# A change to a kernel

A Trainium2 kernel in raw Bass. Each change is traced through the code before it is run; then its result is given, and at the end why.

## The inputs

From the reference program:

~~~python
kernel_name = 'mk_conv_attn_hybrid_d2_conv_nchw256_r4_ddac19'
~~~

The reference program's inputs, by name, type and shape:

~~~text
x: float32 [4, 64, 56, 56]
L0_conv_w1c: float32 [32, 64]
L0_conv_b1c: float32 [32]
L0_conv_w2c: float32 [32, 64]
L0_conv_b2c: float32 [32]
L0_conv_w3c: float32 [64, 64]
L0_conv_b3c: float32 [64]
L0_conv_bn1_g: float32 [32]
L0_conv_bn1_b: float32 [32]
L0_conv_bn1_m: float32 [32]
L0_conv_bn1_v: float32 [32]
L0_conv_cw1: float32 [32, 32]
L0_conv_bn2_g: float32 [32]
L0_conv_bn2_b: float32 [32]
L0_conv_bn2_m: float32 [32]
L0_conv_bn2_v: float32 [32]
L0_conv_cw2: float32 [8, 32]
L0_conv_cw2_b: float32 [8]
L1_attn_att_w: float32 [192]
L1_attn_z_w: float32 [64, 128]
L1_attn_z_b: float32 [64]
L1_attn_r_w: float32 [64, 128]
L1_attn_r_b: float32 [64]
L1_attn_f_w: float32 [64, 128]
L1_attn_f_b: float32 [64]
L1_ffn_Wg: float32 [64, 8]
L1_ffn_bg: float32 [8]
L1_ffn_W1: float32 [8, 64, 256]
L1_ffn_b1: float32 [8, 256]
L1_ffn_W2: float32 [8, 256, 64]
L1_ffn_b2: float32 [8, 64]
~~~

## The kernel

This version passes the check below. Parts that the changes do not touch are left out, as marked.

~~~python
from contextlib import ExitStack
import numpy as np
import concourse.bass as bass
from concourse import mybir
F32 = mybir.dt.float32
F16 = mybir.dt.float16
ALU = mybir.AluOpType
ACT = mybir.ActivationFunctionType
AX = mybir.AxisListType
B, C, H, W = 4, 64, 56, 56
PIX = H * W
PAIRS = B // 2
K, PAD = 7, 3
# ... lines 14 to 17 left out
ROWS = 8
CH = ROWS * W
NCH = H // ROWS
STEPS = 2 * K
# ... lines 22 to 25 left out
BANK = 512
EPS = 1e-5
# ... lines 28 to 30 left out
    at, out = 0, {}
# ... lines 32 to 35 left out
CONV_COLS, CONV_N = columns([
# ... lines 37 to 42 left out
def conv_prepare(nc, x, consts, tok_c, cst, tok, x1, x2p, x3st, x3_dram, x3_sent):
    with ExitStack() as ctx:
        def sb(name, shape, dt=F32):
            return ctx.enter_context(nc.sbuf_tensor(name, shape, dt))
        def sem(name):
            return ctx.enter_context(nc.semaphore(name))
# ... lines 49 to 54 left out
        var = sb("cp_var", [128, PAIRS])
        rstd = sb("cp_rstd", [128, PAIRS])
# ... lines 57 to 60 left out
        psx = ctx.enter_context(nc.psum_tensor("cp_psx", [128, 2, 4, BANK], F32))
# ... lines 62 to 80 left out
        def mat(name, i=0, n=128):
            a = CONV_COLS[name][0] + i * n
            return cst[:, a:a + n]
        with nc.Block() as block:
# ... lines 85 to 106 left out
                def link(ins):
                    n[0] += 1
                    ins.then_inc(dve, 1)
                    v.wait_ge(dve, n[0])
                v.wait_ge(c_in, 16)
                v.tensor_copy(half[:, 0:1], vec("mhalf"))
                v.tensor_copy(half[:, 1:2], vec("mhalf"))
# ... lines 114 to 161 left out
            def _(act):
# ... lines 163 to 165 left out
                for k in range(NCH):
                    act.wait_ge(conv_done, k + 1)
                    ps = psx[:, k % 2, :, 0:CH]
                    rows = slice(PAD + k * ROWS, PAD + (k + 1) * ROWS)
# ... lines 170 to 200 left out
def conv_main(nc, x, cst, front, win, x3_dram, x3_sent, conv_out, tres_in, last_in):
    with ExitStack() as ctx:
        def sb(name, shape, dt=F32):
            return ctx.enter_context(nc.sbuf_tensor(name, shape, dt))
        def psum(name, shape):
            return ctx.enter_context(nc.psum_tensor(name, shape, F32))
        def sem(name):
            return ctx.enter_context(nc.semaphore(name))
# ... lines 209 to 212 left out
        hid = sb("cm_hid", [128, 2, B, CH])
# ... lines 214 to 250 left out
        LAST = STEPS - 1
# ... lines 252 to 254 left out
        def mat(name, n=128):
            a = CONV_COLS[name][0]
            return cst[:, a:a + n]
# ... lines 258 to 267 left out
        tres, xa = tokens_of_front(front), second_window(win)
        with nc.Block() as block:
# ... lines 270 to 382 left out
            def _(act):
# ... lines 384 to 394 left out
                def logits(s):
                    act.wait_ge(logit_done, s + 1)
                    act.activation(lg[:, s % RING, :], ps_lg[:, 0:CH], ACT.Identity,
                                   bias=lane_bias(s)).then_inc(logit_out, 1)
# ... lines 399 to 425 left out
                def widened(c):
# ... lines 427 to 429 left out
                    act.copy(rden[:, :], ps_lg[:, 0:CH]).then_inc(wide_out, 1)
# ... lines 431 to 450 left out
            def _(pe):
                def hidden(s):
# ... lines 453 to 456 left out
                    for q in range(n):
                        for b in range(B):
                            rows = slice(32 * b, 32 * b + 32)
# ... lines 460 to 463 left out
                def logits(s):
# ... lines 465 to 476 left out
                def rotate(c, turn):
                    pe.wait_ge(run_done, min(N, (c + 1) * STEPS + turn))
# ... lines 479 to 516 left out
TT = 128
NT = -(-PIX // TT)
LAST = PIX - (NT - 1) * TT
GROUP = 4
NG = -(-NT // GROUP)
E, HID = 8, 256
HT = E * HID // 128
EP = E // 2
# ... lines 525 to 531 stand in the diff
TVEC = {n: i for i, n in enumerate(["keep", "one", "wa", "wb", "wc", "bz", "br", "bf"])}
def tokens_of_front(front):
    return front[:, 0:PAIRS * PIX].rearrange("p (t n) -> p t n", t=PAIRS)
def second_window(win):
    return win[:, 1, :, :].rearrange("p s n -> p (s n)")[:, 0:PAIRS * PIX].rearrange("p (t n) -> p t n", t=PAIRS)
def columns_of(k):
    return slice(k * CH, (k + 1) * CH) if isinstance(k, int) else bass.ds(k * CH, CH)
def tile_tokens(n):
    return TT if n < NT - 1 else LAST
def group_tiles(g):
    return range(GROUP * g, min(NT, GROUP * (g + 1)))
def attention(nc, tok, tres, xa, xhat, xT, xs, vh, vl, wa, attn, tres_in, last_in, t1_dram, in_t, rden_dram):
    with ExitStack() as ctx:
        def sb(name, shape, dt=F32):
            return ctx.enter_context(nc.sbuf_tensor(name, shape, dt))
        def psum(name, shape):
            return ctx.enter_context(nc.psum_tensor(name, shape, F32))
        def sem(name):
            return ctx.enter_context(nc.semaphore(name))
# ... lines 551 to 555 left out
        DP, DN = 16, CH // 16
# ... lines 557 to 566 left out
        den = sb("at_den", [DP, DN])
        mean = sb("at_mean", [128, PAIRS, 2 * NT])
        var = sb("at_var", [128, PAIRS, 2 * NT])
        rstd = sb("at_rstd", [128, PAIRS, 2 * NT])
        mhalf = sb("at_mhalf", [128, 2 * NT])
        flat = attn[:, :, :].rearrange("p b n -> p (b n)")
        sq = [flat[:, t * NT * 128:(t + 1) * NT * 128].rearrange("p (n c) -> p n c", c=128) for t in range(PAIRS)]
# ... lines 574 to 584 left out
        turned_out = sem("at_turned_out")
        centred = sem("at_centred")
        squared = sem("at_squared")
        var_done = sem("at_var_done")
        mhalf_set = sem("at_mhalf_set")
        rstd_done = sem("at_rstd_done")
        normed = sem("at_normed")
        back = sem("at_back")
        back_out = sem("at_back_out")
# ... lines 594 to 597 left out
        spread = [sem(f"at_spread{t}") for t in range(PAIRS)]
# ... lines 599 to 618 left out
        def mat(name, i=0, n=128):
            a = TOK_COLS[name][0] + i * n
            return tok[:, a:a + n]
# ... lines 622 to 624 left out
        def tiles(s):
# ... lines 626 to 640 left out
        def back_bank(t, g):
            return ps_a if (t * NG + g) % 2 else ps_m[:, RB - 1, :]
        def first_bank(k):
            return ps_s[:, k % 4 // 2, k % 2, 0:CH]
        with nc.Block() as block:
# ... lines 646 to 695 left out
            def _(pe):
                def turn(t, g):
                    if t * NG + g >= 2:
                        pe.wait_ge(turned_out, t * NG + g - 1)
                    for n in group_tiles(g):
                        w = tile_tokens(n)
                        ins = pe.transpose(ps_m[0:w, (t * NG + g) % 2, (n % GROUP) * 128:(n % GROUP) * 128 + 128],
                                           tres[:, t, n * TT:n * TT + w], mat("ident"))
                    ins.then_inc(turned, 1)
                def turn_back(t, g):
                    if t * NG + g >= 2:
                        pe.wait_ge(back_out, t * NG + g - 1)
                    for n in group_tiles(g):
                        w = tile_tokens(n)
                        ins = pe.transpose(back_bank(t, g)[:, (n % GROUP) * TT:(n % GROUP) * TT + w],
                                           xT[0:w, t, n, :], mat("ident")[0:w, 0:w])
                    ins.then_inc(back, 1)
# ... lines 713 to 813 left out
            def _(act):
# ... lines 815 to 840 left out
                def turn_out(t, g):
                    tiles = group_tiles(g)
                    w = tile_tokens(tiles[-1])
                    act.wait_ge(turned, t * NG + g + 1)
                    act.copy(xT[0:w, t, tiles[0]:tiles[-1] + 1, :].rearrange("p n c -> p (n c)"),
                             ps_m[0:w, (t * NG + g) % 2, 0:128 * len(tiles)]).then_inc(turned_out, 1)
                def square(t):
                    act.wait_ge(centred, t + 1)
                    act.activation(sq[t], xT[:, t, :, :], ACT.Square).then_inc(squared, 1)
                def turn_back_out(t, g):
                    tiles = group_tiles(g)
                    n = sum(tile_tokens(a) for a in tiles)
                    act.wait_ge(back, t * NG + g + 1)
                    act.copy(xhat[:, t, tiles[0] * TT:tiles[0] * TT + n],
                             back_bank(t, g)[:, 0:n]).then_inc(back_out, 1)
                def first_half(t):
                    act.wait_ge(back_out, (t + 1) * NG)
                    act.activation(hi[t], xhat[:, t, :], ACT.Identity, bias=vec("one"),
                                   scale=vec("keep")).then_inc(hi_done, 1)
# ... lines 860 to 875 left out
            def _(v):
                n = [0]
                def link(ins):
                    n[0] += 1
                    ins.then_inc(chain, 1)
                    v.wait_ge(chain, n[0])
# ... lines 882 to 886 left out
                def rows(t):
                    return xT[:, t, :, :].rearrange("p n (i c) -> p (n i) c", i=2)
                def add(t):
# ... lines 890 to 894 left out
                def means(t):
                    v.wait_ge(turned_out, NG * (t + 1))
                    link(v.tensor_reduce(mean[:, t, :], rows(t), AX.X, ALU.add))
                    link(v.tensor_scalar(mean[:, t, :], mean[:, t, :], 1.0 / C, None, ALU.mult))
                def centre(t):
                    v.tensor_tensor(rows(t), rows(t), mean[:, t, :].unsqueeze(2).broadcast_to([128, 2 * NT, C]),
                                    ALU.subtract).then_inc(centred, 1)
                def variance(t):
                    v.wait_ge(squared, t + 1)
                    link(v.tensor_reduce(var[:, t, :], sq[t].rearrange("p n (i c) -> p (n i) c", i=2), AX.X, ALU.add))
                    v.tensor_scalar(var[:, t, :], var[:, t, :], 1.0 / C, EPS, ALU.mult, ALU.add).then_inc(var_done, 1)
                def normalize(t):
                    v.wait_ge(rstd_done, t + 1)
                    v.tensor_tensor(rows(t), rows(t), rstd[:, t, :].unsqueeze(2).broadcast_to([128, 2 * NT, C]),
                                    ALU.mult).then_inc(normed, 1)
                def second_half(t):
                    v.wait_ge(hi_done, t + 1)
                    v.scalar_tensor_tensor(out=lo[t], in0=xhat[:, t, :], scalar=vec("keep"), in1=hi[t],
                                           op0=ALU.mult, op1=ALU.subtract).then_inc(split, 1)
# ... lines 914 to 926 left out
                        ins = v.tensor_scalar(proj[part, i, 64 * d:64 * d + 64], mat("drop")[part, 0:64],
                                              vec("wc")[part], None, ALU.mult)
# ... lines 929 to 931 left out
                    v.tensor_copy(proj[part, i, 63:64], vec("wa")[part])
# ... lines 933 to 953 left out
                def invert(n):
                    v.wait_ge(gathered, (n + 1) * 32)
                    v.tensor_tensor(den[:, :], halves[:, 0, :], halves[:, 1, :], ALU.add).then_inc(den_summed, 1)
                    v.wait_ge(den_summed, n + 1)
                    v.reciprocal(den[:, :], den[:, :]).then_inc(inverted, 1)
                def multiply(m, k, n):
                    v.wait_ge(rden_in, (n + 1) * 16)
                    v.tensor_tensor(attn[:, m, columns_of(k)], attn[:, m, columns_of(k)], rden[:, :],
                                    ALU.mult).then_inc(divided, 1)
                def body(b, q, i, par):
                    step = (b, q) if isinstance(q, int) else None
                    for e in range(RO):
                        if b < B:
                            v.wait_ge(rough_done, i * RO + e + 1)
                            v.tensor_reduce(mpart[:, e // NCH, e % NCH:e % NCH + 1], ps_m[0:NORM, e % RB, 0:CH],
                                            AX.X, ALU.max).then_inc(rough_max, 1)
# ... lines 970 to 975 left out
                    if b < B:
                        v.wait_ge(rough_max, i * RO + RO)
                        v.tensor_reduce(mtop[:, :], mpart[:, :, :], AX.X, ALU.max).then_inc(top_done, 1)
# ... lines 979 to 991 left out
def gates_and_experts(nc, tok, ffn_c, wa, xhat, xT, attn, tres, in_t, t1_dram, out):
    with ExitStack() as ctx:
        def sb(name, shape, dt=F32):
            return ctx.enter_context(nc.sbuf_tensor(name, shape, dt))
        def sem(name):
            return ctx.enter_context(nc.semaphore(name))
        R = NT * 2
        NHB = 8
# ... lines 1000 to 1011 stand in the diff
        lg = sb("ge_lg", [128, R, E])
        eq = sb("ge_eq", [128, R, E])
        one1 = sb("ge_one1", [128, R, E])
        best = sb("ge_best", [128, 4, R])
        hid = sb("ge_hid", [128, NHB, CH])
        wide = sb("ge_wide", [128, CH])
        part = sb("ge_part", [128, EP, CH])
        total = sb("ge_total", [128, 2, CH])
        spread16 = sb("ge_spread16", [128, 2 * EP * 128], F16)
        ps = ctx.enter_context(nc.psum_tensor("ge_ps", [128, 8, BANK], F32))
        g3 = hid[:, 0:6, :].rearrange("p (g j) n -> p g j n", j=3)
        own = [attn[:, 2 * t:2 * t + 2, :].rearrange("p b n -> p (b n)") for t in range(PAIRS)]
        sq = [own[t][:, 0:NT * 128].rearrange("p (n c) -> p n c", c=128) for t in range(PAIRS)]
        own16 = [own[t].bitcast(F16).rearrange("p (b n) -> p b n", b=4) for t in range(PAIRS)]
# ... lines 1026 to 1035 stand in the diff
        used = sem("ge_used")
        dve = sem("ge_dve")
        wt_zero = sem("ge_wt_zero")
        cast = sem("ge_cast")
# ... lines 1040 to 1047 stand in the diff
        back = sem("ge_back")
        back_out = sem("ge_back_out")
        hi_done = sem("ge_hi_done")
        split = sem("ge_split")
# ... lines 1052 to 1058 left out
        w_out = sem("ge_w_out")
# ... lines 1060 to 1069 left out
        def mat(name, i=0, n=128):
            cols, tile = (FFN_COLS, ffn) if name in FFN_COLS else (TOK_COLS, tok)
            a = cols[name][0] + i * n
            return tile[:, a:a + n]
# ... lines 1074 to 1081 stand in the diff
        def order(ep):
            return [((2 * ep + a) * 2 + h, a, h) for h in range(2) for a in range(2)]
        def units(eng, body):
            for k in range(NCH):
# ... lines 1086 to 1092 left out
        with nc.Block() as block:
            @block.sync
            def _(sp):
                sp.dma_start(ffn[:, :], ffn_c).then_inc(ffn_in, 16)
                sp.dma_start(tres[:, 1, :], t1_dram[1]).then_inc(in_t[1], 16)
# ... lines 1098 to 1103 left out
                def body(b, k, u, before):
                    sp.wait_ge(res_done, u + 1)
                    i = b % 2
                    sp.dma_start(bass.AP(tensor=out.tensor, offset=b * C * PIX + k * CH, ap=[[PIX, C], [1, CH]]),
                                 tres[64 * i:64 * i + 64, b // 2, columns_of(k)]).then_inc(sent, 16)
# ... lines 1109 to 1111 left out
            def _(pe):
                def gate(t, k, j):
                    n = (t * NCH + k) * 3 + j
                    at = columns_of(k)
# ... lines 1116 to 1120 left out
                    for i in range(2):
                        ins = pe.matmul(ps[64 * i:64 * i + 64, n % 4, 0:CH], wa[:, j * C:(j + 1) * C],
                                        attn[:, 2 * t + i, at], start=False, stop=True, tile_position=(0, 64 * i))
                    ins.then_inc(gate_done, 1)
                def turn(t, g):
                    at, n = tokens_of(g)
                    pe.wait_ge(used, t * NCH + min(NCH, -(-(at + n) // CH)))
                    if g >= 2:
                        pe.wait_ge(turned_out, t * NG + g - 1)
                    elif t > 0:
# ... lines 1131 to 1146 stand in the diff
                    pe.wait_ge(back_out, (t + 1) * NG)
                    for n in range(NT):
                        w = tile_tokens(n)
                        ins = pe.matmul(ps_n[0:w, 1, 16 * n:16 * n + 16], xhat[:, t, n * TT:n * TT + w],
                                        mat("wg", 0, 2 * E), start=True, stop=True)
                    ins.then_inc(logits_done, 1)
                def turn_weights(t, g):
                    pe.wait_ge(w_done, t + 1)
                    if g >= 2:
                        pe.wait_ge(w_out, t * NG + g - 1)
                    for n in group_tiles(g):
                        w = tile_tokens(n)
                        ins = pe.transpose(ps_n[0:16, g % 2, n % GROUP * TT:n % GROUP * TT + w],
# ... lines 1160 to 1188 stand in the diff
                def outer(j, u, before):
                    ep = j // HP2
                    n, a, h = order(ep)[j % HP2]
                    if j % HP2 == 0 and (before or ep >= 2):
                        pe.wait_ge(part_done, u * EP + ep - 1)
                    pe.wait_ge(gelu_done, u * HT + j + 1)
                    ins = pe.matmul(ps_o[64 * a:64 * a + 64, ep % 2, 0:CH], mat("w2", n, C), hid[:, j % NHB, :],
# ... lines 1196 to 1198 left out
                def weights(b, k, u, ep):
                    if ep >= 1 or not (isinstance(u, int) and u == 0):
                        pe.wait_ge(wide_out, u * EP + ep)
                    s = (b % 2) * EP + ep
                    pe.matmul(ps_w[:, 0:CH], spread16[:, s * 128:(s + 1) * 128], wt[:, b // 2, columns_of(k)],
                              start=True, stop=True).then_inc(wide_done, 1)
# ... lines 1205 to 1224 stand in the diff
                            hidden(j)
                        if first % HP2 == 0 and first > 0:
                            weights(b, k, u, first // HP2 - 1)
                        elif first == 0 and before:
                            weights(*before, u - 1, EP - 1)
                        for j in group:
                            if j >= HP2:
                                outer(j - HP2, u, before)
                            elif before:
# ... lines 1234 to 1240 stand in the diff
                    i = b % 2
                    pe.wait_ge(sum_done, u * 3 + 3)
                    pe.matmul(ps_t[64 * i:64 * i + 64, 0:CH], mat("fold", 0, C), total[:, 1, :], start=True,
                              stop=True, tile_position=(0, 64 * i)).then_inc(total_done, 1)
                pe.wait_ge(cast, 2)
                pe.wait_ge(w1l_done, 1)
                pe.wait_ge(tanh_done, 3 * NB)
# ... lines 1248 to 1253 left out
            def _(act):
                def tanh(t, k, j):
                    g = t * NCH + k
                    act.wait_ge(gate_done, 3 * g + j + 1)
                    if j == 0 and g >= 2:
                        act.wait_ge(used, g - 1)
                    act.activation(g3[:, g % 2, j, :], ps[:, (3 * g + j) % 4, 0:CH], ACT.Tanh,
                                   bias=vec("bz") if j == 0 else hb[:, j - 1:j],
# ... lines 1262 to 1278 stand in the diff
                def weight_exp(t):
                    act.wait_ge(diff_done, t + 1)
                    act.activation(best[:, 2, :], best[:, 1, :], ACT.Exp).then_inc(exp_done, 1)
                def weights_half(t, g):
# ... lines 1283 to 1322 stand in the diff
                def body(b, k, u, before):
                    for j in range(HT):
                        n = order(j // HP2)[j % HP2][0]
# ... lines 1326 to 1334 stand in the diff
            @block.vector
            def _(v):
                n_dve = [0]
                def link(ins):
                    n_dve[0] += 1
                    ins.then_inc(dve, 1)
                    v.wait_ge(dve, n_dve[0])
                def residual_of_gates(t, k):
                    g = t * NCH + k
                    at = columns_of(k)
                    z, r, f = (g3[:, g % 2, j, :] for j in range(3))
                    v.wait_ge(in_t[t], 16)
                    v.wait_ge(tanh_done, 3 * (g + 1))
                    v.scalar_tensor_tensor(out=r, in0=r, scalar=1.0, in1=xhat[:, t, at], op0=ALU.add, op1=ALU.mult)
                    link(v.scalar_tensor_tensor(out=f, in0=f, scalar=1.0, in1=z, op0=ALU.add, op1=ALU.mult))
# ... lines 1350 to 1369 stand in the diff
                    v.tensor_tensor(lo[t], xhat[:, t, :], hi[t], ALU.subtract).then_inc(split, 1)
                def biased(t):
                    v.wait_ge(logits_done, t + 1)
                    for a, w in ((0, NT - 1), (NT - 1, NT)):
                        p = TT if a == 0 else LAST
                        bg = mat("bg", 0, 2 * E)[0:p].unsqueeze(1).broadcast_to([p, w - a, 2 * E])
                        ins = v.tensor_tensor(lg[0:p, 2 * a:2 * w, :].rearrange("p (n i) e -> p n (i e)", i=2),
                                              ps_n[0:p, 1, 16 * a:16 * w].rearrange("p (n c) -> p n c", c=16),
                                              bg, ALU.add)
                    link(ins)
# ... lines 1380 to 1388 left out
                def first_expert():
                    largest(0, one1[:, :, :])
                    link(v.scalar_tensor_tensor(out=lg[:, :, :], in0=one1[:, :, :], scalar=-3.0e38, in1=lg[:, :, :],
                                                op0=ALU.mult, op1=ALU.add))
                def second_expert():
                    largest(1, eq[:, :, :])
                    v.tensor_tensor(best[:, 1, :], best[:, 1, :], best[:, 0, :], ALU.subtract).then_inc(diff_done, 1)
                def weights(t):
# ... lines 1397 to 1401 left out
                    link(v.tensor_tensor(eq[:, :, :], eq[:, :, :], wide_best(1), ALU.mult))
                    v.tensor_tensor(lg[:, :, :], one1[:, :, :], eq[:, :, :], ALU.add).then_inc(w_done, 1)
                def weights_out(t, g):
                    at, n = tokens_of(g)
                    v.wait_ge(w_half, t * NG + g + 1)
                    v.tensor_tensor(wt[32:48, t, at:at + n], ps_n[0:16, g % 2, 0:n], wt[0:16, t, at:at + n],
                                    ALU.subtract).then_inc(w_out, 1)
# ... lines 1409 to 1460 stand in the diff
                        if before or ep >= 1:
                            v.wait_ge(part_done, u * EP + ep)
                        v.tensor_copy(wide[:, :], ps_w[:, 0:CH]).then_inc(wide_out, 1)
                        v.wait_ge(o_done, u * EP + ep + 1)
                        v.wait_ge(wide_out, u * EP + ep + 1)
                        if ep == 1 and before:
# ... lines 1467 to 1469 left out
                        v.scalar_tensor_tensor(out=part[:, ep, :], in0=ps_o[:, ep % 2, 0:CH], scalar=mat("b2", ep, 1),
                                               in1=wide[:, :], op0=ALU.add,
                                               op1=ALU.mult).then_inc(part_done, 1)
                        if b == 0:
                            aside(k, ep)
                def residual(b, k, u):
                    i = b % 2
                    at = tres[64 * i:64 * i + 64, b // 2, columns_of(k)]
                    v.wait_ge(total_done, u + 1)
                    v.tensor_tensor(at, at, ps_t[64 * i:64 * i + 64, 0:CH], ALU.add).then_inc(res_done, 1)
                units(v, body)
# ... lines 1481 to 1508 stand in the diff
    tok = np.zeros((128, TOK_N), f)
    ffn = np.zeros((128, FFN_N), f)
    def put(name, a, i=0):
        cols, out = (FFN_COLS, ffn) if name in FFN_COLS else (TOK_COLS, tok)
# ... lines 1513 to 1518 stand in the diff
    put("drop", np.tile(drop, (2, 2)))
    for j, n in enumerate(("z", "r", "f")):
        g = w[f"L1_attn_{n}_w"]
# ... lines 1522 to 1524 left out
        put("wx", m.reshape(128, 128), j)
        put("wa", np.ascontiguousarray(g[:, C:].T), j)
    den = np.zeros((128, 128), f)
    den[C - 1] = den[2 * C - 1] = 1.0
    put("den", den)
    put("fold", np.tile(np.eye(C, dtype=f), (2, 1)))
    put("w1", np.tile(w["L1_ffn_W1"].transpose(1, 0, 2).reshape(C, E * HID), (2, 1)))
# ... lines 1532 to 1538 left out
    put("bg", np.tile(w["L1_ffn_bg"], (128, 2)))
    put("rank", np.tile(np.arange(E, 0, -1, dtype=f), (128, 2)))
# ... lines 1541 to 1550 left out
    v[:, TVEC["wa"]] = np.tile(a[:C], 2)
# ... lines 1552 to 1557 left out
def build(nc, x, conv_c, tok_c, ffn_c, out):
# ... lines 1559 to 1562 left out
    with ExitStack() as whole:
        def sb(name, shape):
            return whole.enter_context(nc.sbuf_tensor(name, shape, F32))
        def sems(name, n):
            return [whole.enter_context(nc.semaphore(f"{name}{i}")) for i in range(n)]
# ... lines 1568 to 1570 left out
        wa = sb("wa", [128, 3 * C])
# ... lines 1572 to 1581 left out
        tres = tokens_of_front(front)
        xT = win_flat[:, 0:PAIRS * NT * 128].rearrange("p (t n c) -> p t n c", t=PAIRS, c=128)
        xhat = second_window(win)
# ... lines 1585 to 1590 left out
def conv_constants(w):
    f = np.float32
    out = np.zeros((128, CONV_N), f)
    def put(name, a, i=0):
        at = CONV_COLS[name][0] + i * a.shape[1]
        out[:, at:at + a.shape[1]] = a
# ... lines 1597 to 1617 left out
    eye = np.eye(128, dtype=f)
# ... lines 1619 to 1622 left out
    for turn in (1, 2):
        put(f"rot{turn}", np.array([[float(p == (b, (q + turn) % NQ, h)) for b, q, h in lanes] for p in lanes], f))
    put("tap_sum_all", np.tile(np.eye(32, dtype=f), (4, 4)))
    b3 = w["L0_conv_b3c"].reshape(NH, 2, 4)
    rows = {n: np.tile(w["L0_conv_" + s], B) for n, s in
# ... lines 1628 to 1630 left out
        rows[n] = np.broadcast_to(b3[:, s].T, (B, 4, NH)).reshape(128)
    rows["cw2b"] = np.tile(w["L0_conv_cw2_b"], 16)
# ... lines 1633 to 1651 left out
~~~

## The check

Each version is built for the chip and then run in the instruction-level simulator with its race detector on. The run must end, and the outputs must be finite and agree with the reference within bounds. A version can fail by a data race, a semaphore race, a deadlock, NaN or inf, wrong values, a read of memory that it has not written, or a refusal by the build. The simulator fills memory that was never written with NaN and refuses most reads of bytes that still belong to an earlier tile. The race detector takes semaphore waits and drains, with what follows from them, as order. Queue order serves between TensorE's matmuls and transposes, except in the row-tile case below; on another engine it does not order a compute instruction's write after an earlier compute instruction's read, whatever the distance. It also counts as data races, when nothing orders them, two engines on one PSUM bank and 32-partition quadrant, reads included; two matmuls from different row tiles of one tiling mode into one bank and quadrant; and two Pool instructions in which different Q7 cores both read or both write the same 16 partitions, the cores being counted from each operand's start partition. A wait on an engine's compute instruction covers its earlier compute instructions. Most reads of SBUF or PSUM bytes last written under another tensor's name are refused, padding included.

## Change 1, to the kernel above

~~~diff
--- before.py
+++ after.py
@@ -525,7 +525,7 @@
 BACK = 13
 NORM = 112
 TOK_COLS, TOK_N = columns([
-    ("ident", 128), ("drop", 128), ("wx", 3 * 128), ("wa", 3 * C), ("den", 128), ("fold", C), ("tvec", 12)])
+    ("ident", 128), ("centre", 128), ("drop", 128), ("wx", 3 * 128), ("wa", 3 * C), ("den", 128), ("fold", C), ("tvec", 12)])
 FFN_COLS, FFN_N = columns([
     ("w1", E * HID), ("w2", HT * C), ("b1", HT), ("b2", EP), ("wg", 2 * E), ("bg", 2 * E), ("rank", 2 * E),
     ("spread", 2 * EP * 128)])
@@ -1000,12 +1000,13 @@
         NB = PAIRS * NCH
         UNITS = B * NCH
         HP2 = HT // EP
+        WIDE_AT = 5
+        TURN_D, BACK_D = 2, 5
         ffn = sb("ffn", [128, FFN_N])
         w1h = sb("w1h", [128, E * HID], F16)
         w1l = sb("w1l", [128, E * HID], F16)
         wt = sb("wt", [128, PAIRS, PIX], F16)
         hb = sb("ge_hb", [128, 2])
-        mean = sb("ge_mean", [128, R])
         var = sb("ge_var", [128, R])
         rstd = sb("ge_rstd", [128, R])
         mhalf = sb("ge_mhalf", [128, R])
@@ -1026,10 +1027,14 @@
         hi = [own16[t][:, 2, :] for t in range(PAIRS)]
         lo = [own16[t][:, 3, :] for t in range(PAIRS)]
         ps_o, ps_w, ps_t, ps_n = ps[:, 2:4], ps[:, 4], ps[:, 5], ps[:, 6:8]
-        def hidden_banks(b):
-            return (0, 1) if b == 0 else (0, 1, 6, 7)
-        def hidden_bank(b, j):
-            return hidden_banks(b)[j % len(hidden_banks(b))]
+        def narrow(b, k):
+            return b == 0 and k < WIDE_AT
+        def hidden_banks(b, k):
+            return (0, 1) if narrow(b, k) else (0, 1, 6, 7)
+        def hidden_bank(b, k, j):
+            return hidden_banks(b, k)[j % len(hidden_banks(b, k))]
+        def back_bank(t, g):
+            return ps[:, 4 + g % 2] if t == 0 else ps_n[:, g % 2]
         ffn_in = sem("ge_ffn_in")
         gate_done = sem("ge_gate_done")
         tanh_done = sem("ge_tanh_done")
@@ -1040,8 +1045,6 @@
         w1l_done = sem("ge_w1l_done")
         turned = sem("ge_turned")
         turned_out = sem("ge_turned_out")
-        centred = sem("ge_centred")
-        squared = sem("ge_squared")
         var_done = sem("ge_var_done")
         rstd_done = sem("ge_rstd_done")
         normed = sem("ge_normed")
@@ -1074,8 +1077,10 @@
         def vec(name):
             a = TOK_COLS["tvec"][0] + TVEC[name]
             return tok[:, a:a + 1]
-        def rows(t):
-            return xT[:, t, :, :].rearrange("p n (i c) -> p (n i) c", i=2)
+        def group_rows(g):
+            return tile_tokens(group_tiles(g)[-1])
+        def rows_of(g):
+            return slice(2 * GROUP * g, min(R, 2 * GROUP * (g + 1)))
         def tokens_of(g):
             tiles = group_tiles(g)
             return tiles[0] * TT, sum(tile_tokens(n) for n in tiles)
@@ -1131,16 +1136,16 @@
                         pe.wait_ge(w_out, t * NG)
                     for n in group_tiles(g):
                         w = tile_tokens(n)
-                        ins = pe.transpose(ps_n[0:w, g % 2, (n % GROUP) * 128:(n % GROUP) * 128 + 128],
-                                           tres[:, t, n * TT:n * TT + w], mat("ident"))
+                        ins = pe.matmul(ps_n[0:w, g % 2, (n % GROUP) * 128:(n % GROUP) * 128 + 128],
+                                        tres[:, t, n * TT:n * TT + w], mat("centre"), start=True, stop=True)
                     ins.then_inc(turned, 1)
                 def turn_back(t, g):
-                    pe.wait_ge(normed, t + 1)
+                    pe.wait_ge(normed, t * NG + g + 1)
                     if g >= 2:
                         pe.wait_ge(back_out, t * NG + g - 1)
                     for n in group_tiles(g):
                         w = tile_tokens(n)
-                        ins = pe.transpose(ps_n[:, g % 2, (n % GROUP) * TT:(n % GROUP) * TT + w],
+                        ins = pe.transpose(back_bank(t, g)[:, (n % GROUP) * TT:(n % GROUP) * TT + w],
                                            xT[0:w, t, n, :], mat("ident")[0:w, 0:w])
                     ins.then_inc(back, 1)
                 def logits(t):
@@ -1160,29 +1165,26 @@
                                            lg[0:w, 2 * n:2 * n + 2, :].rearrange("p r e -> p (r e)"),
                                            mat("ident")[0:w, 0:w])
                     ins.then_inc(w_turned, 1)
-                for k in range(NCH):
+                for i in range(NB):
                     for j in range(3):
-                        gate(0, k, j)
-                    if k >= 2:
-                        turn(0, k - 2)
-                for i in range(3 * NCH):
-                    gate(1, i // 3, i % 3)
-                    if i < 2:
-                        turn(0, NG - 2 + i)
-                    if BACK <= i < BACK + NG:
-                        turn_back(0, i - BACK)
-                pe.wait_ge(ffn_in, 16)
-                logits(0)
+                        gate(*divmod(i, NCH), j)
+                    if 0 <= i - TURN_D < NG:
+                        turn(0, i - TURN_D)
+                    if 0 <= i - BACK_D < NG:
+                        turn_back(0, i - BACK_D)
+                    if i == BACK_D + NG:
+                        pe.wait_ge(ffn_in, 16)
+                        logits(0)
                 for g in range(NG):
                     turn_weights(0, g)
                 def aside(k, j):
                     if k == 0 and j % 2 == 0 and j // 2 < NG:
                         turn(1, j // 2)
-                    if k == 3 and j % 2 == 0 and j // 2 < NG:
+                    if k == 2 and j % 2 == 0 and j // 2 < NG:
                         turn_back(1, j // 2)
-                    if (k, j) == (4, 0):
+                    if (k, j) == (2, 15):
                         logits(1)
-                    for at, groups in (((5, 10), (0, 1)), ((6, 0), (2, 3)), ((6, 6), (4, 5)), ((6, 10), (6,))):
+                    for at, groups in (((3, 14), (0, 1)), ((4, 2), (2, 3)), ((4, 6), (4, 5)), ((4, 10), (6,))):
                         if (k, j) == at:
                             for g in groups:
                                 turn_weights(1, g)
@@ -1205,20 +1207,20 @@
                 def body(b, k, u, before):
                     def hidden(j):
                         n = order(j // HP2)[j % HP2][0]
-                        behind = len(hidden_banks(b))
-                        if b == 1 and isinstance(k, int) and j < 4:
+                        behind = len(hidden_banks(b, k))
+                        if b == 0 and k == WIDE_AT and j < 4:
                             behind = 2
                         if before or j >= behind:
                             pe.wait_ge(gelu_done, u * HT + j - behind + 1)
                         for h, w in enumerate((w1h, w1l)):
-                            ins = pe.matmul(ps[:, hidden_bank(b, j), 0:CH], w[:, n * 128:(n + 1) * 128],
+                            ins = pe.matmul(ps[:, hidden_bank(b, k, j), 0:CH], w[:, n * 128:(n + 1) * 128],
                                             own16[b // 2][:, b % 2, columns_of(k)], start=(h == 0), stop=(h == 1))
                         ins.then_inc(h_done, 1)
                     if b % 2 == 0 and isinstance(k, int) and k == 0:
                         pe.wait_ge(stacked[b // 2], 64)
-                    if b < 2 and isinstance(k, int) and k == 0:
-                        pe.wait_ge(w_out, (b + 1) * NG)
-                    size = 2 if b == 0 else HP2
+                    if b == 0 and k in (0, WIDE_AT):
+                        pe.wait_ge(w_out, NG if k == 0 else 2 * NG)
+                    size = 2 if narrow(b, k) else HP2
                     for first in range(0, HT, size):
                         group = range(first, first + size)
                         for j in group:
@@ -1234,7 +1236,7 @@
                                 outer(HT - HP2 + j, u - 1, True)
                         if HP2 + 2 in group and before:
                             fold(before[0], u - 1)
-                        if b == 0:
+                        if narrow(b, k):
                             for j in group:
                                 aside(k, j)
                 def fold(b, u):
@@ -1262,17 +1264,17 @@
                                    scale=1.0 if j == 0 else 0.5).then_inc(tanh_done, 1)
                 def turn_out(t, g):
                     tiles = group_tiles(g)
-                    w = tile_tokens(tiles[-1])
+                    w = group_rows(g)
+                    here = slice(tiles[0], tiles[-1] + 1)
+                    bank = ps_n[0:w, g % 2, 0:128 * len(tiles)]
                     act.wait_ge(turned, t * NG + g + 1)
-                    act.copy(xT[0:w, t, tiles[0]:tiles[-1] + 1, :].rearrange("p n c -> p (n c)"),
-                             ps_n[0:w, g % 2, 0:128 * len(tiles)]).then_inc(turned_out, 1)
-                def square(t):
-                    act.wait_ge(centred, t + 1)
-                    act.activation(sq[t], xT[:, t, :, :], ACT.Square).then_inc(squared, 1)
+                    act.copy(xT[0:w, t, here, :].rearrange("p n c -> p (n c)"), bank)
+                    act.activation(sq[t][0:w, here, :].rearrange("p n c -> p (n c)"), bank,
+                                   ACT.Square).then_inc(turned_out, 1)
                 def turn_back_out(t, g):
                     at, n = tokens_of(g)
                     act.wait_ge(back, t * NG + g + 1)
-                    act.copy(xhat[:, t, at:at + n], ps_n[:, g % 2, 0:n]).then_inc(back_out, 1)
+                    act.copy(xhat[:, t, at:at + n], back_bank(t, g)[:, 0:n]).then_inc(back_out, 1)
                 def first_half(t):
                     act.wait_ge(back_out, (t + 1) * NG)
                     act.copy(hi[t], xhat[:, t, :]).then_inc(hi_done, 1)
@@ -1283,40 +1285,35 @@
                     at, n = tokens_of(g)
                     act.wait_ge(w_turned, t * NG + g + 1)
                     act.copy(wt[0:16, t, at:at + n], ps_n[0:16, g % 2, 0:n]).then_inc(w_half, 1)
-                act.wait_ge(ffn_in, 16)
-                act.copy(w1h[:, :], mat("w1", 0, E * HID)).then_inc(cast, 1)
-                act.copy(spread16[:, :], mat("spread", 0, 2 * EP * 128)).then_inc(cast, 1)
                 act.wait_ge(dve, 1)
-                for k in range(NCH):
+                for i in range(NB):
                     for j in range(3):
-                        tanh(0, k, j)
-                    if k >= 2:
-                        turn_out(0, k - 2)
-                for i in range(3 * NCH):
-                    tanh(1, i // 3, i % 3)
-                    if i < 2:
-                        turn_out(0, NG - 2 + i)
-                    if i == 5:
-                        square(0)
-                    if BACK <= i < BACK + NG:
-                        turn_back_out(0, i - BACK)
-                first_half(0)
+                        tanh(*divmod(i, NCH), j)
+                    if 0 <= i - TURN_D < NG:
+                        turn_out(0, i - TURN_D)
+                    if 0 <= i - BACK_D < NG:
+                        turn_back_out(0, i - BACK_D)
+                    if i == 3:
+                        act.wait_ge(ffn_in, 16)
+                        act.copy(w1h[:, :], mat("w1", 0, E * HID)).then_inc(cast, 1)
+                    if i == 4:
+                        act.copy(spread16[:, :], mat("spread", 0, 2 * EP * 128)).then_inc(cast, 1)
+                    if i == BACK_D + NG:
+                        first_half(0)
                 weight_exp(0)
-                act.wait_ge(wt_zero, 1)
+                act.wait_ge(wt_zero, 2)
                 for g in range(NG):
                     weights_half(0, g)
                 def aside(k, j):
                     if k == 0 and j % 2 == 1 and j // 2 < NG:
                         turn_out(1, j // 2)
-                    if (k, j) == (1, 11):
-                        square(1)
-                    if k == 3 and j % 2 == 1 and j // 2 < NG:
+                    if k == 2 and j % 2 == 1 and j // 2 < NG:
                         turn_back_out(1, j // 2)
-                    if (k, j) == (4, 1):
+                    if (k, j) == (3, 1):
                         first_half(1)
-                    if (k, j) == (5, 3):
+                    if (k, j) == (3, 11):
                         weight_exp(1)
-                    for at, groups in (((5, 11), (0, 1)), ((6, 1), (2, 3)), ((6, 7), (4, 5)), ((6, 11), (6,))):
+                    for at, groups in (((3, 15), (0, 1)), ((4, 3), (2, 3)), ((4, 7), (4, 5)), ((4, 11), (6,))):
                         if (k, j) == at:
                             for g in groups:
                                 weights_half(1, g)
@@ -1326,9 +1323,9 @@
                         act.wait_ge(h_done, u * HT + j + 1)
                         if before or j >= NHB:
                             act.wait_ge(o_done, u * EP + j // HP2 - 1)
-                        act.activation(hid[:, j % NHB, :], ps[:, hidden_bank(b, j), 0:CH], ACT.Gelu,
+                        act.activation(hid[:, j % NHB, :], ps[:, hidden_bank(b, k, j), 0:CH], ACT.Gelu,
                                        bias=mat("b1", n, 1)).then_inc(gelu_done, 1)
-                        if b == 0:
+                        if narrow(b, k):
                             aside(k, j)
                 act.wait_ge(used, NB)
                 units(act, body)
@@ -1350,20 +1347,19 @@
                     link(v.tensor_tensor(r, r, f, ALU.add))
                     v.scalar_tensor_tensor(out=tres[:, t, at], in0=r, scalar=0.5, in1=tres[:, t, at],
                                            op0=ALU.mult, op1=ALU.add).then_inc(used, 1)
-                def means(t):
-                    v.wait_ge(turned_out, NG * (t + 1))
-                    link(v.tensor_reduce(mean[:, :], rows(t), AX.X, ALU.add))
-                    link(v.tensor_scalar(mean[:, :], mean[:, :], 1.0 / C, None, ALU.mult))
-                def centre(t):
-                    v.tensor_tensor(rows(t), rows(t), mean[:, :].unsqueeze(2).broadcast_to([128, R, C]),
-                                    ALU.subtract).then_inc(centred, 1)
-                def variance(t):
-                    v.wait_ge(squared, t + 1)
-                    link(v.tensor_reduce(var[:, :], sq[t].rearrange("p n (i c) -> p (n i) c", i=2), AX.X, ALU.add))
-                    v.tensor_scalar(var[:, :], var[:, :], 1.0 / C, EPS, ALU.mult, ALU.add).then_inc(var_done, 1)
-                def normalize(t):
-                    v.wait_ge(rstd_done, t + 1)
-                    v.tensor_tensor(rows(t), rows(t), rstd[:, :].unsqueeze(2).broadcast_to([128, R, C]),
+                def by_row(tile, g):
+                    tiles = group_tiles(g)
+                    return tile[0:group_rows(g), tiles[0]:tiles[-1] + 1, :].rearrange("p n (i c) -> p (n i) c", i=2)
+                def variance(t, g):
+                    w = group_rows(g)
+                    v.wait_ge(turned_out, t * NG + g + 1)
+                    link(v.tensor_reduce(var[0:w, rows_of(g)], by_row(sq[t], g), AX.X, ALU.add))
+                    v.tensor_scalar(var[0:w, rows_of(g)], var[0:w, rows_of(g)], 1.0 / C, EPS, ALU.mult,
+                                    ALU.add).then_inc(var_done, 1)
+                def normalize(t, g):
+                    at = by_row(xT[:, t, :, :], g)
+                    v.wait_ge(rstd_done, t * NG + g + 1)
+                    v.tensor_tensor(at, at, rstd[0:group_rows(g), rows_of(g)].unsqueeze(2).broadcast_to(list(at.shape)),
                                     ALU.mult).then_inc(normed, 1)
                 def second_half(t):
                     v.wait_ge(hi_done, t + 1)
@@ -1409,52 +1405,46 @@
                 a = TOK_COLS["tvec"][0] + TVEC["br"]
                 link(v.tensor_scalar(hb[:, :], tok[:, a:a + 2], 0.5, None, ALU.mult))
                 v.memset(lg[:, :, :], 0.0)
-                for t in range(PAIRS):
-                    v.memset(xT[LAST:128, t, NT - 1, :], 0.0)
-                for k in range(NCH):
-                    residual_of_gates(0, k)
-                    if k == 2:
+                for i in range(NB):
+                    residual_of_gates(*divmod(i, NCH))
+                    if 0 <= i - TURN_D < NG:
+                        variance(0, i - TURN_D)
+                    if 0 <= i - TURN_D - 1 < NG:
+                        normalize(0, i - TURN_D - 1)
+                    if i == 5:
                         v.wait_ge(cast, 1)
                         v.tensor_tensor(w1l[:, :], mat("w1", 0, E * HID), w1h[:, :], ALU.subtract).then_inc(w1l_done, 1)
-                residual_of_gates(1, 0)
-                means(0)
-                centre(0)
-                residual_of_gates(1, 1)
-                variance(0)
-                residual_of_gates(1, 2)
-                normalize(0)
-                for k in range(3, NCH):
-                    residual_of_gates(1, k)
-                biased(0)
-                first_expert()
+                    if i == BACK_D + NG:
+                        biased(0)
+                        first_expert()
                 second_expert()
                 weights(0)
-                v.wait_ge(wt_zero, 1)
+                v.wait_ge(wt_zero, 2)
                 for g in range(NG):
                     weights_out(0, g)
                 def aside(k, ep):
-                    if (k, ep) == (0, 3):
-                        means(1)
-                    if (k, ep) == (1, 0):
-                        centre(1)
-                    if (k, ep) == (1, 2):
-                        variance(1)
-                    if (k, ep) == (2, 2):
-                        normalize(1)
-                    if (k, ep) == (3, 3):
+                    for at, groups in (((0, 1), (0, 1)), ((0, 2), (2, 3)), ((0, 3), (4, 5)), ((1, 0), (6,))):
+                        if (k, ep) == at:
+                            for g in groups:
+                                variance(1, g)
+                    for at, groups in (((1, 0), (0, 1)), ((1, 1), (2, 3)), ((1, 2), (4, 5)), ((1, 3), (6,))):
+                        if (k, ep) == at:
+                            for g in groups:
+                                normalize(1, g)
+                    if (k, ep) == (2, 3):
                         biased(1)
-                    if (k, ep) == (4, 0):
-                        second_half(1)
-                    if (k, ep) == (4, 1):
+                    if (k, ep) == (3, 0):
                         first_expert()
-                    if (k, ep) == (4, 2):
+                    if (k, ep) == (3, 1):
                         second_expert()
-                    if (k, ep) == (5, 0):
+                    if (k, ep) == (3, 2):
                         weights(1)
-                    for at, groups in (((5, 2), (0, 1)), ((5, 3), (2, 3)), ((6, 1), (4, 5)), ((6, 2), (6,))):
+                    for at, groups in (((3, 3), (0, 1)), ((4, 0), (2, 3)), ((4, 1), (4, 5)), ((4, 2), (6,))):
                         if (k, ep) == at:
                             for g in groups:
                                 weights_out(1, g)
+                    if (k, ep) == (5, 0):
+                        second_half(1)
                 def body(b, k, u, before):
                     for ep in range(EP):
                         v.wait_ge(wide_done, u * EP + ep + 1)
@@ -1481,28 +1471,41 @@
                 residual(B - 1, NCH - 1, UNITS - 1)
             @block.gpsimd
             def _(pool):
-                def root(t):
-                    pool.wait_ge(var_done, t + 1)
-                    pool.tensor_tensor(rstd[:, :], var[:, :], mhalf[:, :], ALU.pow).then_inc(rstd_done, 1)
+                def root(t, g):
+                    w = group_rows(g)
+                    pool.wait_ge(var_done, t * NG + g + 1)
+                    pool.tensor_tensor(rstd[0:w, rows_of(g)], var[0:w, rows_of(g)], mhalf[0:w, rows_of(g)],
+                                       ALU.pow).then_inc(rstd_done, 1)
+                pool.memset(mhalf[:, :], -0.5).then_inc(wt_zero, 1)
+                pool.wait_ge(wt_zero, 1)
+                for g in range(NG):
+                    root(0, g)
                 pool.memset(wt[:, :, :], 0.0).then_inc(wt_zero, 1)
-                pool.memset(mhalf[:, :], -0.5).then_inc(wt_zero, 1)
                 pool.wait_ge(wt_zero, 2)
-                root(0)
                 pool.wait_ge(hi_done, 1)
                 pool.tensor_tensor(lo[0], xhat[:, 0, :], hi[0], ALU.subtract).then_inc(split, 1)
                 def body(b, k, u, before):
+                    if b == 0 and k == 1:
+                        root(1, NG - 1)
                     pool.wait_ge(part_done, u * EP + 2)
                     pool.tensor_tensor(total[:, 0, :], part[:, 0, :], part[:, 1, :], ALU.add).then_inc(sum_done, 1)
+                    if b == 0 and k == 0:
+                        root(1, 0)
+                        root(1, 1)
                     pool.wait_ge(part_done, u * EP + 3)
                     pool.wait_ge(sum_done, u * 3 + 1)
                     pool.tensor_tensor(total[:, 0, :], total[:, 0, :], part[:, 2, :], ALU.add).then_inc(sum_done, 1)
+                    if b == 0 and k == 0:
+                        root(1, 2)
+                        root(1, 3)
                     pool.wait_ge(part_done, u * EP + 4)
                     pool.wait_ge(sum_done, u * 3 + 2)
                     if before:
                         pool.wait_ge(total_done, u)
                     pool.tensor_tensor(total[:, 1, :], total[:, 0, :], part[:, 3, :], ALU.add).then_inc(sum_done, 1)
-                    if b == 0 and k == 1:
-                        root(1)
+                    if b == 0 and k == 0:
+                        root(1, 4)
+                        root(1, 5)
                 units(pool, body)
 def token_constants(w):
     f = np.float32
@@ -1513,6 +1516,7 @@
         at = cols[name][0] + i * a.shape[1]
         out[:a.shape[0], at:at + a.shape[1]] = a
     put("ident", np.eye(128, dtype=f))
+    put("centre", np.kron(np.eye(2, dtype=f), np.eye(C, dtype=f) - f(1.0 / C)))
     drop = np.eye(C, dtype=f)
     drop[C - 1, :] = -1.0
     drop[C - 1, C - 1] = 0.0
~~~

### Trace

1. Hunks in order.
- `TOK_COLS` gains `centre` (128 columns, 512 B).
- `WIDE_AT`, `TURN_D`, `BACK_D` arrive and `mean` (200 B) goes.
- `narrow`, `hidden_banks(b, k)`, `back_bank` pick PSUM banks. `centred`/`squared` go, and `group_rows`, `rows_of` replace `rows`.
- PE: `turn` becomes a matmul with `centre`, and `turn_back` waits per group. The gate loop is merged and the asides move earlier.
- ACT: `turn_out` copies and squares out of PSUM. The casts move and `wt_zero` is awaited at 2.
- DVE: `variance` and `normalize` per group.
- Pool: `root(t, g)` per group, with `mhalf` set first.
- Host: `centre` is filled.

2. Constants: NT = 25, LAST = 64, NG = 7, NCH = 7, R = 50, NB = 14, HT = 16, EP = HP2 = 4. `group_rows(6)` = 64, `rows_of(0)` = 0:8, `rows_of(6)` = 48:50. `by_row` for g=6 is [64, 2, 64] against `rstd[0:64, 48:50]` broadcast, so the shapes agree; for g=3 it is [128, 8, 64] against columns 24:32.

3. Arithmetic of `centre`. The matmul gives tres[:, tokens].T @ centre, [w, 128]. `kron(eye(2), eye(64) - 1/64)` is block diagonal and symmetric, so each image half becomes x minus its 64-channel mean. `1/C` is still applied to the sum of squares, then EPS. The result equals the old one up to rounding. Four `start=True` matmuls share a bank, each in its own 128 columns. The Trainium skill's PSUM page says such a start clears bits, not data, and nothing accumulates there later. Closed.

4. Does a squared group overwrite `attn` that gates still read? `sq[0]` group g covers columns 512g to 512g+511 of `attn[:, 0]`. `turn(0, g)` waits `used` for ceil(512(g+1)/448): 2, 3, 4, 5, 6, 7, 7. `used` k follows `tanh_done`, which follows the gates of chunk k. Group 6 spills over columns 3136..3199, that is `attn[0:64, 1, 0:64]`, read by chunk 0, and `used` is 7 by then. The same counts plus 7 serve t = 1. Closed.

5. May `turn_back_out(0, g)` overwrite `xhat[:, 0]` while `residual_of_gates` reads it? The chain back ← normed ← rstd_done ← var_done ← turned_out ← turned ← `used` covers all tokens up to 512(g+1), and later chunks lie beyond them. The scalar_tensor_tensor that reads `xhat` comes before the instruction carrying `used`, so it is covered. Closed.

6. Merged loop by hand.
- i=2: PE waits `used`≥2 in `turn(0,0)`. DVE has run residual 0 and 1 with no group work before them. ACT i=2 copies and squares, then DVE i=2 runs `variance(0,0)` (turned_out≥1).
- i=5: PE `turn(0,3)` needs used 5, from DVE i=4. `turn_back(0,0)` needs normed 1, from DVE i=3. DVE i=5 waits cast 1, from ACT i=3, where the cast's own wait is only for the first SP DMA.
- i=8: the last turn; used 7 is enough.
- i=11: `turn_back(0,6)` needs normed 7, from DVE i=9.
- i=12: `logits(0)` waits back_out 7 (ACT i=11), and DVE `biased(0)` waits logits_done. PE then issues gate 13, which needs earlier tanh work, and ACT is not held by DVE's i=12 group work since used 13 precedes `biased`.

No cycle.

7. Banks here: gates 0-3, turns 6/7, `back_bank(0, g)` 4/5. `turn_back(0,g)` for g≥2 waits back_out g-1, the count after group g-2. `logits(0)` waits all seven, so the ACT reads of 4 and 5 are over before `ps_w` and `ps_t` are written. Bank 7 at `logits(0)` was last read by `turn_out(0,5)`, before back_out 7. Closed.

8. Removed memset of `xT[LAST:128, t, NT-1]`: is that area read? ACT, DVE and `turn_back` all use 0:w with w = 64 there. `sq`, `var` and `rstd` likewise. No unwritten bytes are read.

9. Pool. `mhalf` memset gives wt_zero 1, which is waited before the roots; `wt` memset gives 2, which ACT and DVE await. Only Pool increments it, so wait 1 is unambiguous. Every operand starts at partition 0, so each core keeps its own partitions. For t=1, `variance(1,g)` rewrites `var` after DVE had waited rstd_done for t=0; `root(1,g)` rewrites `rstd` after a DVE instruction later than `normalize(0,g)`. Ordered both ways.

10. DVE hazards: the reduce is linked before the in-place scale, and `normalize` waits rstd_done, which follows turned_out on the square. The earlier ACT copy into `xT` is covered. `hi[t]` overlaps `sq[t]` in columns 3136..3199; `first_half` waits back_out, which lies after the last variance read and after the ACT square itself. Closed.

11. Asides for t=1, k=0 and 1. ACT turns out group g at (0, 2g+1). DVE at (0,1), (0,2), (0,3) needs turned_out up to 9, 11, 13, from ACT (0,3), (0,7), (0,11); (1,0) needs 14 from (0,13). Pool `root(1,0..5)` follow part_done 2, 3, 4, each just before the matching variances, and `root(1,6)` opens k=1. DVE `normalize(1,6)` at (1,3) needs rstd_done 14. DVE (1,1) also runs a residual on total_done 1; Pool made its sum before `root(1,6)`. No cycle.

12. k=2: `turn_back(1,0)` at (2,0) writes bank 6, last read by `turn_out(1,6)` at (0,13); PE has waited gelu_done 31, a later ACT instruction. `turn_back(1,6)` at (2,12) needs normed 14 from DVE (1,3), whose last `outer` is issued in PE group (2, 2-3). `logits(1)` at (2,15) waits back_out 14, from ACT (2,13). Closed.

13. k=3 and 4, the tightest. `turn_weights(1,0)` at (3,14) waits w_done 2 from DVE (3,2), which needs `outer` 11; that is issued in group (14,15) before the aside. The exp behind it is ACT (3,11), waiting DVE (3,1), whose `outer` 7 is in group (10,11). At (4,2), w_out 8 and 9 come from DVE (3,3), whose `outer` 15 is in group (2,3) before the aside. At (4,6), w_out 10 and 11 come from DVE (4,0), `outer` 3 in group (6,7). At (4,10), w_out 12 comes from DVE (4,1), `outer` 7. ACT halves at (3,15), (4,3), (4,7), (4,11) follow. No deadlock.

14. Widening at k=5: PE waits w_out 14, so all readers of banks 6/7 are done. j=0 waits gelu 79 (unit 4, j=14, bank 0), j=1 waits 80 (bank 1), j=2 and 3 use 6 and 7, j=4 waits gelu of j=0. At b=1, k=0 both sides use four banks, so distance 4 is right. `hid` slots keep their o_done wait, and `outer` of the previous unit comes in group 0-3, before hidden 4. Closed.

15. `second_half(1)` at (5,0) gives split 2 after Pool's split 1, well before pair 1 is needed at b=2. Its hi_done 2 is from ACT (3,1). `lg` is rewritten by `biased(1)` after DVE saw w_half for every group of t=0, so PE's reads are over.

16. Space: `tok` grows 512 B over the whole kernel, `mean` gives back 200 B in the last phase. The shapes of `win`, `front` and the other phases' buffers are left out, so the total cannot be formed. What is printed shows a large but not provably full SBUF. This stays a residual risk, as do the left-out lines of `units` and of `stacked`.

17. Weighing: no fault found. The riskiest new access is the square into `attn` while the gates of t=0 run, closed by `pe.wait_ge(used, t * NCH + min(NCH, -(-(at + n) // CH)))`. The forecast is a pass, with SBUF growth as the main doubt.

Verdict before the run: it passes the check (chance of passing: 84 in 100).

### Result

The version passed the check. It also gave the right result on a Trainium2 chip.

## Why change 1 passed

A near version deadlocked:

~~~text
DeadlockException: Deadlock detected!
simulate(): machine quiescent with 5 timeline(s) still parked — deadlock:
  Core 0: PE waits for DVE, DVE waits for PE.
  The program has branches, so an instruction said to be still to come may never run.
  Core 0: PE is stuck at I-15531 (EventSemaphore, just before kernel.py:1216): ge_w_out (Sem214) is 13 and must be >= 14. DVE I-18791 (TensorTensor, kernel.py:1403) would add 1, but comes 4 instructions after I-18784, where DVE is stuck.
[cut]
~~~

From that version to this one:

~~~diff
--- before.py
+++ after.py
@@ -1183,7 +1183,7 @@
                     if k == 2 and j % 2 == 0 and j // 2 < NG:
                         turn_back(1, j // 2)
-                    if (k, j) == (3, 0):
+                    if (k, j) == (2, 15):
                         logits(1)
-                    for at, groups in (((4, 2), (0, 1)), ((4, 6), (2, 3)), ((4, 10), (4, 5)), ((4, 14), (6,))):
+                    for at, groups in (((3, 14), (0, 1)), ((4, 2), (2, 3)), ((4, 6), (4, 5)), ((4, 10), (6,))):
                         if (k, j) == at:
                             for g in groups:
@@ -1312,7 +1312,7 @@
                     if (k, j) == (3, 1):
                         first_half(1)
-                    if (k, j) == (3, 13):
+                    if (k, j) == (3, 11):
                         weight_exp(1)
-                    for at, groups in (((4, 3), (0, 1)), ((4, 7), (2, 3)), ((4, 11), (4, 5)), ((4, 15), (6,))):
+                    for at, groups in (((3, 15), (0, 1)), ((4, 3), (2, 3)), ((4, 7), (4, 5)), ((4, 11), (6,))):
                         if (k, j) == at:
                             for g in groups:
@@ -1432,13 +1432,13 @@
                             for g in groups:
                                 normalize(1, g)
+                    if (k, ep) == (2, 3):
+                        biased(1)
                     if (k, ep) == (3, 0):
-                        biased(1)
+                        first_expert()
                     if (k, ep) == (3, 1):
-                        first_expert()
+                        second_expert()
                     if (k, ep) == (3, 2):
-                        second_expert()
-                    if (k, ep) == (3, 3):
                         weights(1)
-                    for at, groups in (((4, 0), (0, 1)), ((4, 1), (2, 3)), ((4, 2), (4, 5)), ((4, 3), (6,))):
+                    for at, groups in (((3, 3), (0, 1)), ((4, 0), (2, 3)), ((4, 1), (4, 5)), ((4, 2), (6,))):
                         if (k, ep) == at:
                             for g in groups:
~~~

The easiest place to break was the PE wait `pe.wait_ge(w_out, NG if k == 0 else 2 * NG)` at k = 5, where it needs 14. It sits ahead of the hidden groups. In those groups PE also issues the previous unit's last work: `weights(*before, u - 1, EP - 1)` and `outer(HT - HP2 + j, u - 1, True)`. Anything DVE does after ep 3 of unit 4 therefore lies behind that wait.

The line that keeps it right is the DVE list ending `((4, 2), (6,))`. DVE (4, 2) needs outer 11 of unit 4, which PE issues in group (14, 15) of that unit, before the wait. Its w_half 14 comes from ACT (4, 11), after PE's `turn_weights(1, 6)` at (4, 10).

The near version had `((4, 3), (6,))`. Groups 4 and 5 at (4, 2) brought w_out to 7 + 6 = 13, and the fourteenth needed ep 3 of unit 4. PE held that work behind its own wait. The message matches: `ge_w_out` is 13, must be 14, and the DVE TensorTensor that adds the last comes after the point where DVE is stuck. That point is likely the wide_done wait of ep 3. The rule comes from the code: a PE wait at the head of a unit, ahead of the groups in which PE issues the previous unit's last work, may not need what the previous unit's ep 3 leads to.

The trace in hindsight. The forecast was right. Step 13 comes closest to deciding: it recounts correctly that w_out 8 to 12 are reached, with `outer` 7 in group (10, 11) ahead of the (4, 10) aside. It stops there. Step 14 then takes "PE waits w_out 14" as reached, without naming DVE (4, 2) and outer 11 in group (14, 15); that wait is exactly where the near version hung. The closing step ranked the square into `attn` as the riskiest access, while the tight spot was this wait.

The result settles the doubt of step 16 about space and the left-out `units` and `stacked` lines. Step 11's residual at DVE (1, 1) rested on left-out lines.

To carry over. When side work is moved earlier in a software-pipelined loop and a later unit opens with a wait for all of it, trace the last increment of that count to its producer, and check that the producer needs nothing issued after the wait.
